# A change to a kernel

A Trainium2 kernel in raw Bass. Each change is traced through the code before it is run; then its result is given, and at the end why.

## The reference

~~~python
import numpy as np
import jax
import jax.numpy as jnp
def _softmax(x, axis=-1):
    return jax.nn.softmax(x, axis=axis)
def _gelu(x):
    return jax.nn.gelu(x, approximate=True)
def _silu(x):
    return jax.nn.silu(x)
def _sigmoid(x):
    return jax.nn.sigmoid(x)
def _layernorm(x, axis=-1, eps=1e-05):
    m = jnp.mean(x, axis=axis, keepdims=True)
    v = jnp.var(x, axis=axis, keepdims=True)
    return (x - m) / jnp.sqrt(v + eps)
def _scatter_add(tgt, idx, src, axis=0):
    return tgt.at[idx].add(src)
def _segment_sum(src, seg, n):
    return jax.ops.segment_sum(src, seg, n)
kernel_name = 'mk_seq_preln_d1_jaxref_r8_418462'
def setup_inputs(seed: int=0):
    np.random.seed(seed)
    _w = jnp.asarray
    def _L0_attn_setup():
        import jax, jax.numpy as jnp
        import numpy as np
        key = jax.random.key(seed)
        k1, k2, k3 = jax.random.split(key, 3)
        B, S, D, N = (2, 256, 128, 16)
        H = D // N
        x = jax.random.normal(k1, (B, S, D), dtype=jnp.float32)
        W_qkv = jax.random.normal(k2, (N, D, 3 * H), dtype=jnp.float32) / np.sqrt(D).astype(np.float32)
        W_out = jax.random.normal(k3, (N, H, D), dtype=jnp.float32) / np.sqrt(D).astype(np.float32)
        return {'x': x, 'W_qkv': W_qkv, 'W_out': W_out}
    _L0_attn_in = _L0_attn_setup()
    def _L0_ffn_setup():
        import jax, jax.numpy as jnp
        import numpy as np
        E, K = (8, 2)
        B, S, H, F = (2, 256, 128, 512)
        EPS = 1e-12
        def _expert_ffn(xf, Wi_e, bi_e, Wg_e, bg_e, Wo_e, bo_e, g_e, b_e):
            h = jax.nn.gelu(xf @ Wi_e + bi_e, approximate=False) * jax.nn.sigmoid(xf @ Wg_e + bg_e)
            r = xf + (h @ Wo_e + bo_e)
            mu = jnp.mean(r, axis=-1, keepdims=True)
            var = jnp.mean(jnp.square(r - mu), axis=-1, keepdims=True)
            return (r - mu) * jax.lax.rsqrt(var + EPS) * g_e + b_e
        key = jax.random.key(seed)
        ks = jax.random.split(key, 8)
        s = 0.02
        return {'x': jax.random.normal(ks[0], (B, S, H), jnp.float32), 'Wr': jax.random.normal(ks[1], (H, E), jnp.float32) * s, 'br': jnp.zeros((E,), jnp.float32), 'Wi': jax.random.normal(ks[2], (E, H, F), jnp.float32) * s, 'bi': jnp.zeros((E, F), jnp.float32), 'Wg': jax.random.normal(ks[3], (E, H, F), jnp.float32) * s, 'bg': jnp.zeros((E, F), jnp.float32), 'Wo': jax.random.normal(ks[4], (E, F, H), jnp.float32) * s, 'bo': jnp.zeros((E, H), jnp.float32), 'gamma': jnp.ones((E, H), jnp.float32), 'beta': jnp.zeros((E, H), jnp.float32)}
    _L0_ffn_in = _L0_ffn_setup()
    _d = {'L0_attn_x': _L0_attn_in['x'], 'L0_attn_W_qkv': _L0_attn_in['W_qkv'], 'L0_attn_W_out': _L0_attn_in['W_out'], 'L0_ffn_Wr': _L0_ffn_in['Wr'], 'L0_ffn_br': _L0_ffn_in['br'], 'L0_ffn_Wi': _L0_ffn_in['Wi'], 'L0_ffn_bi': _L0_ffn_in['bi'], 'L0_ffn_Wg': _L0_ffn_in['Wg'], 'L0_ffn_bg': _L0_ffn_in['bg'], 'L0_ffn_Wo': _L0_ffn_in['Wo'], 'L0_ffn_bo': _L0_ffn_in['bo'], 'L0_ffn_gamma': _L0_ffn_in['gamma'], 'L0_ffn_beta': _L0_ffn_in['beta']}
    _x0 = _d['L0_attn_x']
    _d['L0_attn_x'] = jax.random.normal(jax.random.fold_in(jax.random.key(seed), 1), (16, 512, 128), dtype=_x0.dtype)
    del _x0
    return _d
def reference(L0_attn_x, L0_attn_W_qkv, L0_attn_W_out, L0_ffn_Wr, L0_ffn_br, L0_ffn_Wi, L0_ffn_bi, L0_ffn_Wg, L0_ffn_bg, L0_ffn_Wo, L0_ffn_bo, L0_ffn_gamma, L0_ffn_beta):
    def _L0_attn_ref(x, W_qkv, W_out):
        import jax, jax.numpy as jnp
        import numpy as np
        B, S, D = x.shape
        head_dim = W_qkv.shape[-1] // 3
        qkv = jnp.einsum('bsd,ndh->bnsh', x, W_qkv)
        q, k, v = jnp.split(qkv, 3, axis=-1)
        scale = jnp.asarray(1.0 / np.sqrt(head_dim), dtype=x.dtype)
        attn = jnp.einsum('bnqh,bnkh->bnqk', q, k) * scale
        mask = jnp.asarray(-10000000000.0, dtype=x.dtype) * (1.0 - jnp.tril(jnp.ones((S, S), dtype=x.dtype)))
        attn = jax.nn.softmax(attn + mask, axis=-1)
        out = jnp.einsum('bnqk,bnkh->bnqh', attn, v)
        out = out.reshape(B, -1, S)
        return jnp.einsum('bds,nhd->bsd', out, W_out)
    def _L0_ffn_ref(x, Wr, br, Wi, bi, Wg, bg, Wo, bo, gamma, beta):
        import jax, jax.numpy as jnp
        import numpy as np
        E, K = (8, 2)
        B, S, H, F = (2, 256, 128, 512)
        EPS = 1e-12
        def _expert_ffn(xf, Wi_e, bi_e, Wg_e, bg_e, Wo_e, bo_e, g_e, b_e):
            h = jax.nn.gelu(xf @ Wi_e + bi_e, approximate=False) * jax.nn.sigmoid(xf @ Wg_e + bg_e)
            r = xf + (h @ Wo_e + bo_e)
            mu = jnp.mean(r, axis=-1, keepdims=True)
            var = jnp.mean(jnp.square(r - mu), axis=-1, keepdims=True)
            return (r - mu) * jax.lax.rsqrt(var + EPS) * g_e + b_e
        b, s, h = x.shape
        T = b * s
        xf = x.reshape(T, h)
        probs = jax.nn.softmax(xf @ Wr + br, axis=-1)
        topw, topi = jax.lax.top_k(probs, K)
        topw = topw / jnp.sum(topw, axis=-1, keepdims=True)
        c = jnp.zeros((T, E), x.dtype).at[jnp.arange(T)[:, None], topi].set(topw)
        y = jax.vmap(_expert_ffn, in_axes=(None, 0, 0, 0, 0, 0, 0, 0, 0))(xf, Wi, bi, Wg, bg, Wo, bo, gamma, beta)
        out = jnp.einsum('te,eth->th', c, y)
        return out.reshape(b, s, h)
    x = L0_attn_x
    x = x + _L0_attn_ref(_layernorm(x, axis=-1), L0_attn_W_qkv, L0_attn_W_out)
    x = x + _L0_ffn_ref(_layernorm(x, axis=-1), L0_ffn_Wr, L0_ffn_br, L0_ffn_Wi, L0_ffn_bi, L0_ffn_Wg, L0_ffn_bg, L0_ffn_Wo, L0_ffn_bo, L0_ffn_gamma, L0_ffn_beta)
    return x
_drawn_inputs = setup_inputs
def setup_inputs(seed=0):
    import zlib
    import numpy as np
    out = dict(_drawn_inputs(seed))
    spreads = {'L0_ffn_br': (0.0, 0.1),
     'L0_ffn_bi': (0.0, 0.8),
     'L0_ffn_bg': (0.0, 0.8),
     'L0_ffn_bo': (0.0, 0.34),
     'L0_ffn_gamma': (1.0, 0.2),
     'L0_ffn_beta': (0.0, 0.1)}
    factors = {'L0_ffn_Wi': 5.908, 'L0_ffn_Wg': 8.0, 'L0_ffn_Wo': 5.387}
    for name, (base, spread) in spreads.items():
        noise = np.random.default_rng([zlib.crc32(name.encode()), seed]).standard_normal(out[name].shape)
        drawn = base * np.exp(spread * noise) if base else spread * noise
        out[name] = jnp.asarray(drawn.astype(out[name].dtype))
    for name, factor in factors.items():
        out[name] = (out[name] * factor).astype(out[name].dtype)
    return out
~~~

## The kernel

This version passes the check below. Parts that the changes do not touch are left out, as marked.

~~~python
import concourse.bass as bass
from concourse import mybir
from contextlib import ExitStack
def attention_and_routed_experts(nc, x, w_qkv, w_out, wr, br, wi, bi, wg, bg, wo, bo, gamma, beta, out,
                                 BATCHES=16):
    F32, F32R, BF16, I32 = mybir.dt.float32, mybir.dt.float32r, mybir.dt.bfloat16, mybir.dt.int32
    ALU, ACT, AX = mybir.AluOpType, mybir.ActivationFunctionType, mybir.AxisListType
    B, S, D = x.shape
    NH, _, HD3 = w_qkv.shape
    HD = HD3 // 3
    E, _, F = wi.shape
    P = 128
    NT = S // P
    G = 4
    NG = NH // G
    GROUPS_ALL = BATCHES * NG
    R = 32
    TERMS = 3
    C = TERMS + 1
    MROW = TERMS
    SCALE = float(HD) ** -0.5
    LN_EPS, EXPERT_EPS = 1e-5, 1e-12
    MASK = -1e10
    ctx = ExitStack()
    with ctx:
        part = ctx
        def sb(name, shape, dt=F32):
            return part.enter_context(nc.sbuf_tensor(name, shape, dt))
        def pb(name, shape, dt=F32):
            return part.enter_context(nc.psum_tensor(name, shape, dt))
        def sem(name):
            return ctx.enter_context(nc.semaphore(name))
        TT = BATCHES * NT
        NTOK = TT * P
        BR = 2 * P
        REGION = NTOK + BR
        BLOCKS = NTOK * 2 // BR + E - 1
        LEAST = NTOK * 2 // BR
        SPARE = BLOCKS - LEAST
        ROW = D + 2
        FC = F // P
        BIG = 2.0 * E
        rows_d = nc.dram_tensor("rows_scratch", (E * REGION + SPARE * BR, ROW), F32).ap()
        y2_d = nc.dram_tensor("y2_scratch", (2 * NTOK + (E + SPARE) * BR + 1, D), F32).ap()
        q_d = nc.dram_tensor("q_scratch", (NH * HD, C, S), F32).ap()
        k_d = nc.dram_tensor("k_scratch", (NH * HD, C, S), F32).ap()
        max_d = nc.dram_tensor("max_scratch", (2, G, S), F32).ap()
        att_d = nc.dram_tensor("att_scratch", (2, 2, NH, S // HD, 4 * HD), F32).ap()
        ident = sb("ident", [P, P])
        ones_mat = sb("ones_mat", [P, P])
        identb = sb("identb", [P, P], BF16)
        maskneg = sb("maskneg", [P, P], BF16)
# ... lines 53 to 109 left out
        xn = sb("xn", [P, NT, D])
# ... lines 111 to 120 left out
        PT_OFF = [0, 512, 1024, 896]
        PT_COLS = 1280
# ... lines 123 to 130 left out
        sa = pb("sa", [P, 2, 2, S])
# ... lines 132 to 150 left out
        sa_written, sa_read = sem("sa_written"), sem("sa_read")
        maxT_written, maxT_done = sem("maxT_written"), sem("maxT_done")
        st_written, exp_done, masked = sem("st_written"), sem("exp_done"), sem("masked")
        pv_written, pv_read = sem("pv_written"), sem("pv_read")
        rden_done, rscale_done, on_done = sem("rden_done"), sem("rscale_done"), sem("on_done")
        on_stored = [sem(f"on_stored{k}") for k in range(2)]
        att_loaded, x1_done, rows_stored = sem("att_loaded"), sem("x1_done"), [sem(f"rows_stored{k}") for k in range(2)]
        r_const, r_chain = sem("r_const"), sem("r_chain")
        shifted_done, exp_ready, chosen_done = sem("shifted_done"), sem("exp_ready"), sem("chosen_done")
        rank_done, dest_done = sem("rank_done"), sem("dest_done")
        bias_zero, bias_loaded, ffn_loaded, b_up_done = (sem("bias_zero"), sem("bias_loaded"), sem("ffn_loaded"),
                                                         sem("b_up_done"))
        w_hi_done, w_lo_done = sem("w_hi_done"), sem("w_lo_done")
        pads_made, runs_done, pads_stored = sem("pads_made"), sem("runs_done"), sem("pads_stored")
        A_STEPS = ((3, (0, 1)), (3, (2, 3)), (2, (0, 1)), (2, (2, 3)), (1, (0, 1, 2, 3)), (0, (0, 1, 2, 3)))
        NA, NB_ = len(A_STEPS), 3 * G
        HEAD_OF = (2, 3, 0, 1)
        SLOT = {
            0: "SR A0 B0 a0 B1 PV0 A1 B2 Rc a1 B3 mT mE A2 B4 mW AR XL a2 B5 Rd A3 V B6 a3 B7 CM Re A4 B8 PV1 PV2 PV3 OT a4 B9 mR A5 B10 RC Rf a5 B11 ON",
            1: "SR A0 B0 a0 B1 PV0 out S0 A1 B2 a1 B3 mT mE A2 S1 B4 mW a2 B5 A3 S2 B6 a3 B7 ln2 A4 B8 S3 PV1 PV2 PV3 OT a4 B9 mR rs2 A5 B10 RC a5 B11 ON zn",
            2: "SR A0 B0 a0 B1 PV0 S4 A1 B2 a1 B3 mT mE A2 S5 B4 mW a2 B5 zT ln A3 S6 B6 a3 B7 A4 LG B8 S7 PV1 PV2 PV3 OT a4 B9 mR rs1 A5 B10 RC LGa a5 B11 ON xn",
            3: "SR A0 Ra B0 a0 B1 PV0 A1 B2 a1 B3 mT mE A2 EX B4 mW a2 B5 xT A3 Rb B6 a3 B7 Q A4 Ql B8 PV1 PV2 PV3 OT K a4 B9 mR A5 B10 RC Kl ST a5 B11 ON",
        }
        AHEAD = {"SR": 4, "A": 3, "a": 3, "mT": 2, "mE": 2, "mW": 2, "mR": 2, "B": 1, "PV": 0, "OT": 0, "RC": 0, "ON": 0}
        BATCH_OF = {"ln": 2, "rs1": 2, "xn": 2, "xT": 2, "Q": 2, "Ql": 2, "K": 2, "Kl": 2, "ST": 2, "V": 1, "XL": 0,
                    "AR": -1, "out": -1, "ln2": -1, "rs2": -1, "zn": -1, "zT": -1, "LG": -1, "LGa": -1,
                    "Ra": -1, "EX": -1, "Rb": -1, "Rc": -2, "Rd": -2, "CM": -2, "Re": -2, "Rf": -2, "S": -2}
        FIRST = "ln rs1 xn xT Q Ql K Kl ST SR0 SR1 SR2 SR3 V"
        ONCE = {-1: "WL8", 1: "SU0", 2: "SU1", 4: "SU2", 5: "SU3", 6: "WL0", 7: "WL1", 8: "WL2", 9: "WL3", 10: "WL4",
                11: "WL5", 12: "WL6", 13: "WL7"}
        LAST = """PD BU AR Rc- Rd- CM- Re- Rf- W0 W1 W2 out ln2 S0- rs2 zn S1- W3 W4 W5 W6 zT W7 W8 LG LGa S2- S3- Ra EX
                  S4- S5- Rb Rc Rd CM Re Rf S6- S7- RU S0 S1 S2 S3 S4 S5 S6 S7 TB W9 W10 W11 W12 W13 W14 W15"""
        def schedule():
            for token in FIRST.split():
                kind = token if token in BATCH_OF else token.rstrip("0123456789")
                yield kind, 0, int(token[len(kind):] or 0)
            for s in range(-3, GROUPS_ALL):
                if s in ONCE:
                    yield ONCE[s][:2], int(ONCE[s][2:]), 0
                for token in SLOT[s % NG].split():
                    kind = token if token in BATCH_OF else token.rstrip("0123456789")
                    if kind in AHEAD:
                        n = s + AHEAD[kind]
                        if 0 <= n < GROUPS_ALL and not (kind == "SR" and n < NG):
                            yield kind, int(token[len(kind):] or 0), n
                    else:
# ... lines 197 to 199 left out
        def tail():
            for token in LAST.split():
                name = token.rstrip("-")
                kind = name if name in BATCH_OF else name.rstrip("0123456789")
                yield kind, int(name[len(kind):] or 0), BATCHES - 1 - token.count("-")
        ORDER, TAIL = list(schedule()), list(tail())
        MISC_USERS = ("xT", "Q", "K", "V", "zT", "LG", "CM", "BU")
        MISC_ORDER = [(kind, n) for kind, _, n in ORDER + TAIL if kind in MISC_USERS]
        def misc_use(kind, b):
            return MISC_ORDER.index((kind, b)) + 1
        def load_attention(sp, n):
            for stored in on_stored:
                sp.wait_ge(stored, 16 * 2 * (n + 1))
            if n > 0:
                sp.wait_ge(x1_done, n)
            for mm in range(2):
                sp.dma_start(att[64 * mm:64 * mm + 64, :, :],
                             att_d[n % 2, mm, :, :, :].rearrange("n p f -> p n f")).then_inc(att_loaded, 16)
        def pool_sequence(pool, kind, k, n):
            if kind == "rs2":
                inverse_deviation(pool, n, var2_done, rstd2_done, rstd2)
            elif kind == "out":
# ... lines 222 to 224 left out
                pool.tensor_tensor(rows, rows, att[:, :, :].rearrange("p n (t m) -> p t n m", m=HD),
                                   ALU.add).then_inc(x1_done, 1)
            elif kind == "zn":
                if n >= 2:
                    pool.wait_ge(rows_stored[n % 2], 16 * 2 * NT * (n // 2))
                    pool.wait_ge(misc_written, misc_use("zT", n - 2))
                pool.wait_ge(nmean2_done, n + 1)
                normalise(pool, n, lambda i: xn2[:, n % 2, i, 0:D], lambda i: x_all[:, n * NT + i, :], rstd2_done,
                          rstd2, nmean2, ln2_done)
            elif kind == "S":
                pool.wait_ge(dest_done, n + 1)
                pool.indirect_dma_start(rows_d, bass.IndirectOffsetOnAxis(dest[:, n % 2, k:k + 1], 0),
                                        xn2[:, n % 2, k % NT, :], None).then_inc(rows_stored[n % 2], 16)
        def pe_sequence(pe, kind, k, n):
            if kind == "zT":
# ... lines 240 to 261 left out
        def act_sequence(act, kind, k, n):
            if kind == "zT":
                act.wait_ge(misc_written, misc_use("zT", n))
                nc.scalar.activation(xn2T[:, :], misc[:, :], ACT.Copy).then_inc(zT_done, 1)
            elif kind == "EX":
                act.wait_ge(shifted_done, n + 1)
                nc.scalar.activation(ex[:, :, :], shifted[:, :, :], ACT.Exp).then_inc(exp_ready, 1)
        def dve_sequence(dve, kind, k, n):
            V = nc.vector
            tiles = slice(n * NT, (n + 1) * NT)
            def over_e(ap):
                return ap.unsqueeze(2).broadcast_to([P, NT, E])
            ie = iota_e[:, :].unsqueeze(1).broadcast_to([P, NT, E])
            def largest(src, c):
                dve_link(dve, V.tensor_reduce(pm[:, :, c], src[:, :, :], AX.X, ALU.max))
            def choice(src, c, at):
                dve_link(dve, V.tensor_tensor(tmp[:, :, :], src[:, :, :], over_e(pm[:, :, c]), ALU.is_lt))
                dve_link(dve, V.scalar_tensor_tensor(tmp[:, :, :], tmp[:, :, :], BIG, ie, ALU.mult, ALU.add))
                dve_link(dve, V.tensor_reduce(at, tmp[:, :, :], AX.X, ALU.min))
                dve_link(dve, V.tensor_tensor(oh[:, c, :, :], ie, over_e(at), ALU.is_equal))
# ... lines 282 to 286 left out
            elif kind == "LGa":
                dve.wait_ge(misc_written, misc_use("LG", n))
                V.tensor_tensor(logits_all[:, tiles, :], misc[:, 0:NT * E].rearrange("p (i e) -> p i e", i=NT),
                                br_bc[:, :].unsqueeze(1).broadcast_to([P, NT, E]), ALU.add).then_inc(logits_done, 1)
            elif kind == "Ra":
                dve.wait_ge(logits_done, n + 1)
# ... lines 293 to 308 left out
            elif kind == "Rd":
                choice(pr2, 1, first[:, :])
                V.tensor_tensor(chosen[:, 0:NT, :], oh[:, 0, :, :], oh[:, 1, :, :], ALU.add).then_inc(chosen_done, 1)
            elif kind == "Re":
                dve_link(dve, V.tensor_tensor(sm[:, :], pm[:, :, 0], pm[:, :, 1], ALU.add))
# ... lines 314 to 316 left out
            elif kind == "Rf":
                at = region[:, :] if n == 0 else slot[:, (n - 1) % 2, NT, :]
                dve.wait_ge(misc_written, misc_use("CM", n))
                V.tensor_tensor(slot[:, n % 2, :, :], misc[:, 0:(NT + 1) * E].rearrange("p (t e) -> p t e", e=E),
                                at.unsqueeze(1).broadcast_to([P, NT + 1, E]), ALU.add).then_inc(rank_done, 1)
                dve.wait_ge(rank_done, n + 1)
                dve_link(dve, V.tensor_tensor(tmp2[:, :, :, :], oh[:, :, :, :],
# ... lines 324 to 329 left out
        def inverse_deviation(pool, b, var_done, rstd_done, rs_):
            pool.wait_ge(var_done, b + 1)
            pool.tensor_tensor(rs_[:, :], rs_[:, :], minus_half[:, 0:NT], ALU.pow).then_inc(rstd_done, 1)
        def normalise(pool, b, dst, src, rstd_done, rs_, nm_, ready):
            pool.wait_ge(rstd_done, b + 1)
            for i in range(NT):
                last = pool.tensor_scalar(dst(i), src(i), nm_[:, i:i + 1], rs_[:, i:i + 1], ALU.add, ALU.mult)
            last.then_inc(ready, 1)
        def misc_free(pe, kind, b):
            at = misc_use(kind, b) - 1
            if at:
                before, b_ = MISC_ORDER[at - 1]
                done, count = {"xT": (xT_done, b_ + 1), "Q": (lo_done, 2 * b_ + 1), "K": (lo_done, 2 * b_ + 2),
                               "V": (vaug_done, b_ + 1), "zT": (zT_done, b_ + 1), "LG": (logits_done, b_ + 1),
                               "CM": (rank_done, b_ + 1), "BU": (b_up_done, 1)}[before]
                pe.wait_ge(done, count)
        def transposes(src):
            for i in range(NT):
                last = nc.tensor.transpose(misc[:, i * P:(i + 1) * P], src(i), ident[:, :])
            last.then_inc(misc_written, 1)
        count = {"chain": 0, "const": 0}
        made = {}
        def dve_link(dve, ins):
            count["chain"] += 1
            ins.then_inc(r_chain, 1)
            dve.wait_ge(r_chain, count["chain"])
        def statistics(dve, src, st_, mv_, rs_, nm_, nmean_done, var_done):
            V = nc.vector
            for i in range(NT):
                last = V.bn_stats(st_[:, i, :], src(i))
            dve_link(dve, last)
            for i in range(NT):
                last = V.bn_aggr(mv_[:, i, :], st_[:, i, :])
            dve_link(dve, last)
            V.tensor_scalar(rs_[:, :], mv_[:, :, 1], LN_EPS, None, ALU.add).then_inc(var_done, 1)
            V.tensor_scalar(nm_[:, :], mv_[:, :, 0], -1.0, None, ALU.mult).then_inc(nmean_done, 1)
        def pool_const(pool, ins):
            count["const"] += 1
            ins.then_inc(r_const, 1)
            pool.wait_ge(r_const, count["const"])
        def pool_iota(pool, dst, pattern, base, per_partition):
            width = 1
            for _, size in pattern:
                width *= size
            pool_const(pool, pool.iota(iota_i[:, 0:width], pattern=pattern, base=base, channel_multiplier=per_partition))
            pool_const(pool, pool.tensor_copy(dst, iota_i[:, 0:width]))
        attention.close()
        part = ctx
        w_hi = [sb(n, [P, E * F], F32R) for n in ("wi_hi", "wg_hi")]
        wo_sb = sb("wo_sb", [P, E * FC * D])
        route = part = ExitStack()
        pads = sb("pads", [P, E + SPARE, 2, ROW])
        pad_id = sb("pad_id", [P, E + SPARE, 2], I32)
        one_e = sb("one_e", [P, E])
        counts = sb("counts", [P, E])
        counts_i = sb("counts_i", [P, E], I32)
        ntile = sb("ntile", [P, E])
        tend = sb("tend", [P, E])
        offset = sb("offset", [P, E + 1])
        step_ = sb("step", [P, E])
        passed = sb("passed", [P, BLOCKS, E])
        start_f = sb("start_f", [P, BLOCKS])
        block = route.enter_context(nc.Block())
        @block.sync
        def _(sp):
            def load_row(b):
                sp.dma_start(x_row[:, :, :], x[b, :, :].rearrange("(i p) d -> p i d", p=P)).then_inc(x_loaded, 16)
            def stack(b):
                if b > 0:
                    for g in range(NG):
                        sp.wait_ge(stacked[g], 16 * (1 + G) * b)
                else:
                    sp.wait_ge(rows_filled, 32)
                for half, (hi, lo, to, hi_rows, lo_row) in enumerate(((q_hi, q_lo, q_d, slice(0, 3, 2), 1),
                                                                      (k_hi, k_lo, k_d, slice(0, 2), 2))):
                    sp.wait_ge(hi_done, 2 * b + half + 1)
                    sp.wait_ge(lo_done, 2 * b + half + 1)
                    sp.dma_start(to[:, hi_rows, :], hi[:, :].bitcast(F32).unsqueeze(1).broadcast_to([P, 2, S]))\
                        .then_inc(qk_stored, 16)
                    sp.dma_start(to[:, lo_row, :], lo[:, :].bitcast(F32)).then_inc(qk_stored, 16)
            def load_group(n):
# ... lines 411 to 428 left out
            sp.dma_start(wr_sb[:, :], wr).then_inc(w_loaded, 16)
            sp.dma_start(br_bc[:, :], br.rearrange("(a e) -> a e", a=1).broadcast_to([P, E])).then_inc(w_loaded, 16)
            sp.wait_ge(lo_filled, 1)
            for fill, to in ((q_lo, q_d), (k_lo, k_d)):
# ... lines 433 to 500 left out
        def _(pool):
            n_ = 0
            def c_(ins):
                nonlocal n_
                n_ += 1
                ins.then_inc(const_a, 1)
                pool.wait_ge(const_a, n_)
# ... lines 508 to 548 left out
            for kind, k, n in ORDER:
# ... lines 550 to 554 left out
                elif kind == "xn":
                    if n > 0:
                        pool.wait_ge(misc_written, misc_use("xT", n - 1))
                    pool.wait_ge(nmean1_done, n + 1)
                    normalise(pool, n, lambda i: xn[:, i, :], lambda i: x_row[:, i, :], rstd1_done, rstd, nmean,
# ... lines 560 to 571 left out
                elif kind == "ON":
# ... lines 573 to 582 left out
                    pool.tensor_tensor(o_n[:, n % 2, :, :, :], by_m[:, :, 0:HD, :],
                                       r_scale[:, :, :].unsqueeze(2).broadcast_to([P, 2, HD, HD]),
                                       ALU.mult).then_inc(on_done, 1)
            for kind, k, n in TAIL:
                pool_sequence(pool, kind, k, n)
                if kind == "PD":
# ... lines 589 to 591 left out
                              channel_multiplier=2).then_inc(pads_made, 1)
                    pool.wait_ge(pads_made, 2)
                    pool.tensor_copy(pads[:, :, :, D], pad_id[:, :, :])
                    pool.memset(pads[:, :, :, D + 1], -1.0).then_inc(pads_made, 1)
        @block.tensor
        def _(pe):
            def a_step(n, s, bank):
                (i, heads), g = A_STEPS[s], n % NG
                if bank == 0:
                    if s == 0:
                        pe.wait_ge(stacked[g], 16 * (1 + G) * (n // NG + 1))
                    if n > 0 or s >= 2:
                        pe.wait_ge(sa_read, NA * n + s - 1)
                width = max(2 * P, P * (i + 1))
                each = len(heads) // 2
                for h in range(each):
                    nc.tensor.matmul(sa[:, s % 2, bank, h * 2 * P:h * 2 * P + width], q_stack[:, g, i * P:(i + 1) * P],
                                     k_pad[:, G * g + heads[bank * each + h], 0:width], start=True, stop=True)
                diagonal = sa[:, s % 2, bank, :].rearrange("p (e k) -> p e k", e=each)[:, :, i * P:(i + 1) * P]
                last = nc.tensor.matmul(diagonal, identb[:, :], maskneg[:, :].unsqueeze(1).broadcast_to([P, each, P]),
                                        start=False, stop=True, skip_group_check=True)
                if bank == 1:
                    last.then_inc(sa_written, 1)
            def b_step(n, t):
                third, j, g = t // G, HEAD_OF[t % G], n % NG
                if t == 0:
                    pe.wait_ge(max_landed[g], 16 * (n // NG + 1))
                if n == 0 and t == 0:
                    pe.wait_ge(wsum_done, 1)
                if n > 0 or t >= 2:
                    pe.wait_ge(exp_done, NB_ * n + t - 1)
                for kk, at, w in ([(0, 0, 512)], [(1, 0, 384)], [(3, 0, 256), (2, 256, 256)])[third]:
                    last = nc.tensor.matmul(st[:, t % 2, at:at + w], k_pad[:, G * g + j, kk * P:(kk + 1) * P],
                                            q_stack[:, g, S - w:S], start=True, stop=True)
                last.then_inc(st_written, 1)
            def pv_part(n, kk):
                b, g = n // NG, n % NG
                if kk < 3:
                    pe.wait_ge(masked, NB_ * n + G * (kk + 1))
                if kk == 0:
                    pe.wait_ge(vaug_done, b + 1)
                    pe.wait_ge(pv_read, n)
                for j in range(G):
                    w = S - kk * P
                    last = nc.tensor.matmul(pv[R * j:R * j + R, kk * P:S], v_aug[:, b % 2, kk, G * g + j, :],
                                            probs[:, n % 2, j, PT_OFF[kk]:PT_OFF[kk] + w],
                                            start=(kk == 0), stop=True, skip_group_check=True)
                if kk == NT - 1:
                    last.then_inc(pv_written, 1)
            pe.wait_ge(consts, 1)
            pe.wait_ge(w_loaded, 16 * 6)
            nc.tensor.matmul(st[:, 0, 0:D], ones_mat[:, :], wout[:, :], start=True, stop=True).then_inc(wsum_written, 1)
            for kind, k, n in ORDER:
                pe_sequence(pe, kind, k, n)
# ... lines 646 to 660 left out
                elif kind in ("Q", "K"):
                    misc_free(pe, kind, n)
                    pe.wait_ge(xT_done, n + 1)
                    nc.tensor.matmul(misc[:, :], (wq if kind == "Q" else wk)[:, :], xnT[:, :],
                                     start=True, stop=True).then_inc(misc_written, 1)
                elif kind == "V":
                    misc_free(pe, "V", n)
# ... lines 668 to 679 left out
        def _(act):
            act.wait_ge(consts, 1)
            nc.scalar.activation(act_first[:, :], minus_half[:, 0:1], ACT.Exp)
            for kind, k, n in ORDER:
                act_sequence(act, kind, k, n)
                if kind == "xT":
                    act.wait_ge(misc_written, misc_use("xT", n))
                    if n > 0:
                        act.wait_ge(misc_written, misc_use("V", n - 1))
                    nc.scalar.activation(xnT[:, :], misc[:, :], ACT.Copy).then_inc(xT_done, 1)
                elif kind in ("Q", "K"):
                    if kind == "Q" and n > 0:
                        act.wait_ge(qk_stored, 16 * 4 * n)
                    act.wait_ge(misc_written, misc_use(kind, n))
                    dst, scale = (q_hi, SCALE) if kind == "Q" else (k_hi, 1.0)
                    nc.scalar.activation(dst[:, :], misc[:, :], ACT.Copy, scale=scale).then_inc(hi_done, 1)
                elif kind == "V":
                    act.wait_ge(misc_written, misc_use("V", n))
                    if n >= 2:
                        act.wait_ge(pv_written, NG * (n - 1))
                    else:
                        act.wait_ge(v_zero, 2)
                    nc.scalar.activation(v_aug[:, n % 2, :, :, 0:HD],
                                         misc[:, :].rearrange("p (i n h) -> p i n h", i=NT, h=HD),
                                         ACT.Copy).then_inc(vaug_done, 1)
                    if n == 0:
                        act.wait_ge(wsum_written, 1)
                        for j in range(G):
                            rows = slice(R * j, R * j + R)
                            src = st[rows, 0, 0:D].rearrange("p (g j m) -> p g j m", g=NG, j=G)[:, :, j, :]
                            for mm in range(2):
                                last = nc.scalar.activation(wsum[rows, :, mm, :], src, ACT.Copy)
                        last.then_inc(wsum_done, 1)
                elif kind == "B":
                    third, j = k // G, HEAD_OF[k % G]
                    if k == 0 and n >= 2:
                        act.wait_ge(pv_written, n - 1)
                    act.wait_ge(st_written, NB_ * n + k + 1)
                    lo, w, at = ((0, 512, 0), (512, 384, 0), (896, 384, 128))[third]
                    nc.scalar.activation(probs[:, n % 2, j, lo:lo + w], st[:, k % 2, at:at + w],
                                         ACT.Exp).then_inc(exp_done, 1)
            for kind, k, n in TAIL:
                act_sequence(act, kind, k, n)
                if kind == "W":
                    e, m = k // 2, k % 2
                    act.wait_ge(ffn_loaded, 16 * 2 * E)
                    act.wait_ge(pv_written, GROUPS_ALL)
                    nc.scalar.activation(w_hi[m][:, e * F:(e + 1) * F], w_lo[m][:, e * F:(e + 1) * F].bitcast(F32),
                                         ACT.Copy).then_inc(w_hi_done, 1)
        @block.vector
        def _(dve):
            V = nc.vector
            V.memset(q_lo[:, :].bitcast(F32), 0.0)
            V.memset(k_lo[:, :].bitcast(F32), 1.0).then_inc(lo_filled, 1)
            for kind, k, n in ORDER:
# ... lines 735 to 744 left out
                elif kind in ("Ql", "Kl"):
                    hi, lo, scale = (q_hi, q_lo, SCALE) if kind == "Ql" else (k_hi, k_lo, 1.0)
                    if n == 0:
                        dve.wait_ge(rows_filled, 32)
                    dve.wait_ge(hi_done, 2 * n + (1 if kind == "Ql" else 2))
                    V.scalar_tensor_tensor(lo[:, :], misc[:, :], scale, hi[:, :].bitcast(F32),
                                           ALU.mult, ALU.subtract).then_inc(lo_done, 1)
                elif kind == "a":
# ... lines 753 to 755 left out
                    V.tensor_reduce(neg_max[:, n % 2, heads[0]:heads[-1] + 1, i], scores[:, :, 0:(i + 1) * P],
                                    AX.X, ALU.max, negate=True).then_inc(sa_read, 1)
                elif kind == "mE":
                    dve.wait_ge(maxT_written, n + 1)
                    if n + 1 < GROUPS_ALL:
                        dve.wait_ge(sa_written, NA * (n + 1) + 3)
                    if n >= 2:
                        dve.wait_ge(max_stored, 16 * (n - 1))
                    V.tensor_copy(neg_maxT[:, n % 2, :], sa[0:G * NT, 0, 1, S - P:S]).then_inc(maxT_done, 1)
                elif kind == "OT":
                    dve.wait_ge(pv_written, n + 1)
# ... lines 767 to 775 left out
            for kind, k, n in TAIL:
                dve_sequence(dve, kind, k, n)
                if kind == "BU":
                    dve.wait_ge(misc_written, misc_use("BU", n))
                    V.tensor_scalar(b_up[:, 0, :], misc[:, 0:E * FC], 1.0, None, ALU.mult)
                    V.tensor_scalar(b_up[:, 1, :], misc[:, E * FC:2 * E * FC], 0.5, None, ALU.mult).then_inc(b_up_done, 1)
                    dve.wait_ge(pv_written, GROUPS_ALL)
                    V.memset(one_e[:, :], 1.0)
# ... lines 784 to 815 left out
        experts = part = ExitStack()
        UNROLL = 8
        NX, NR = 8, 4
        NY = 4
# ... lines 820 to 827 left out
        hid = sb("hid", [P, 2, FC, BR])
        res = sb("res", [P, NR, 2, D])
        st6 = sb("st6", [P, 2, 2, 6])
        mean_var = sb("mean_var", [P, NR, 2, 2])
        inv_dev = sb("inv_dev", [P, NR, 2])
        z = sb("z", [P, NR, 2, D])
        up = pb("up", [P, 4, F])
        y_ps = [pb(f"y_ps{h}", [P, D]) for h in range(2)]
        xt_ps = pb("xt_ps", [P, BR])
        gb_ps = misc[:, 0:2 * D]
        gathered = [sem(f"gathered{u}") for u in range(NX)]
        scattered = [sem(f"scattered{u}") for u in range(NR)]
        xt_written, xhi_done, xlo_done = sem("xt_written"), sem("xhi_done"), sem("xlo_done")
        wi_copied, wg_copied = sem("wi_copied"), sem("wg_copied")
        up_written, up_read = sem("up_written"), sem("up_read")
        hid_done, gb_written = sem("hid_done"), sem("gb_written")
        y_written, res_done, ve_done, dev_done = sem("y_written"), sem("res_done"), sem("ve_done"), sem("dev_done")
        z_done, x_chain, z_chain = sem("z_done"), sem("x_chain"), sem("z_chain")
        comb_loaded = [sem(f"comb_loaded{u}") for u in range(NY)]
        comb_done, c_chain, out_stored = sem("comb_done"), sem("c_chain"), sem("out_stored")
        block = experts.enter_context(nc.Block())
        def rounds(s, n, each):
            return each * (s // n + 1)
        def stages(eng, stage_fns):
            most = max(lag for lag, _ in stage_fns)
            def step(s, u):
                for lag, fn in stage_fns:
                    if isinstance(s, int) and not 0 <= s - lag < BLOCKS:
                        continue
                    fn(s - lag, (u - lag) % UNROLL)
            least = min(lag for lag, _ in stage_fns)
            for s in range(least, BLOCKS + most):
                step(s, s % UNROLL)
        def expert_registers(eng, name):
            regs = [eng.alloc_register(f"{name}_expert{u}") for u in range(UNROLL)]
            def load(s, u):
                eng.reg_load(regs[u], expert[0:1, bass.ds(s, 1)])
            return load, lambda u: eng.snap(regs[u], min_val=0, max_val=E - 1)
        def before(s, n):
            return isinstance(s, int) and s < n
        @block.sync
        def _(sp):
            regs = [sp.alloc_register(f"sp_row{u}") for u in range(UNROLL)]
            for s in range(BLOCKS):
                u = s % NX
                sp.reg_load(regs[u], row_start[0:1, s:s + 1])
                at = sp.snap(regs[u], min_val=0, max_val=E * REGION + (SPARE - 1) * BR)
                if s >= NX:
                    sp.wait_ge(res_done, s - NX + 1)
                sp.dma_start(xg[:, u, :, :], rows_d[bass.ds(at, BR), :].rearrange("(p h) d -> p h d", h=2))\
                    .then_inc(gathered[u], 16)
        @block.gpsimd
        def _(pool):
            def deviation(s, u):
                pool.wait_ge(ve_done, s + 1)
                r = u % NR
                pool.tensor_tensor(inv_dev[:, r, :], inv_dev[:, r, :], minus_half[:, 0:2],
                                   ALU.pow).then_inc(dev_done, 1)
            def scatter(s, u):
                pool.wait_ge(z_done, s + 1)
                for h in range(2):
                    pool.indirect_dma_start(y2_d, bass.IndirectOffsetOnAxis(to_row[:, u, h:h + 1], 0),
                                            z[:, u % NR, h, :], None).then_inc(scattered[u % NR], 16)
            stages(pool, [(2, deviation), (3, scatter)])
            for r in range(NR):
                pool.wait_ge(scattered[r], rounds(BLOCKS - 1 - (BLOCKS - 1 - r) % NR, NR, 32))
        @block.tensor
        def _(pe):
            load_expert, expert_of = expert_registers(pe, "pe")
            def transpose_x(s, u):
                pe.wait_ge(gathered[u], rounds(s, NX, 16))
                if not before(s, 1):
                    pe.wait_ge(xlo_done, s)
                for h in range(2):
                    last = nc.tensor.transpose(xt_ps[:, h * P:(h + 1) * P], xg[:, u, h, 0:D], ident[:, :])
                last.then_inc(xt_written, 1)
            def up_projections(s, u):
                b2 = u % 2
                pe.wait_ge(wi_copied, s + 1)
                pe.wait_ge(wg_copied, s + 1)
                pe.wait_ge(xlo_done, s + 1)
                pe.wait_ge(xhi_done, s + 1)
                for bank in range(4):
                    m = bank % 2
                    if not before(s, 1):
                        pe.wait_ge(up_read, 4 * s + (bank - 3))
                    for half in range(2):
                        c = 2 * (bank // 2) + half
                        hi = w_cur[:, b2, 2 * m, c * P:(c + 1) * P]
                        lo = w_cur[:, b2, 2 * m + 1, c * P:(c + 1) * P]
                        dst = up[:, bank, half * BR:(half + 1) * BR]
                        nc.tensor.matmul(dst, lo, xt_hi[:, b2, :], start=True, stop=False)
                        nc.tensor.matmul(dst, hi, xt_lo[:, b2, :], start=False, stop=False)
                        last = nc.tensor.matmul(dst, hi, xt_hi[:, b2, :], start=False, stop=True)
                    last.then_inc(up_written, 1)
            def down(s, u):
                e = expert_of(u)
                pe.wait_ge(hid_done, 2 * s + 2)
                if not before(s, 1):
                    pe.wait_ge(res_done, s)
                for h in range(2):
                    nc.tensor.matmul(y_ps[h][:, :], b_sel[:, bass.ds(e * P, P)], b_stack[:, 0:D],
                                     start=True, stop=False)
                    for c in range(FC):
                        last = nc.tensor.matmul(y_ps[h][:, :], hid[:, u % 2, c, h * P:(h + 1) * P],
                                                wo_sb[:, bass.ds(e * (FC * D) + c * D, D)],
                                                start=False, stop=(c == FC - 1))
                last.then_inc(y_written, 1)
            def gamma_beta(s, u):
                e = expert_of(u)
                if not before(s, 1):
                    pe.wait_ge(z_done, s)
                nc.tensor.matmul(gb_ps, b_sel[:, bass.ds(e * P, P)], b_stack[:, D:3 * D],
                                 start=True, stop=True).then_inc(gb_written, 1)
            stages(pe, [(0, up_projections), (0, load_expert), (1, down), (-2, transpose_x), (2, gamma_beta)])
        @block.scalar
        def _(act):
            load_expert, expert_of = expert_registers(act, "act")
            def copy_weights(s, u):
                e = expert_of(u)
                if not before(s, 2):
                    act.wait_ge(up_written, 4 * s - 4)
                nc.scalar.activation(w_cur[:, u % 2, 0, :], w_hi[0][:, bass.ds(e * F, F)], ACT.Copy)
                nc.scalar.activation(w_cur[:, u % 2, 1, :], w_lo[0][:, bass.ds(e * F, F)],
                                     ACT.Copy).then_inc(wi_copied, 1)
            def activations(s, u):
                if not before(s, 2):
                    act.wait_ge(hid_done, 2 * s - 2)
                for bank in range(4):
                    m = bank % 2
                    act.wait_ge(up_written, 4 * s + (bank + 1))
                    for half in range(2):
                        c = 2 * (bank // 2) + half
                        src = up[:, bank, half * BR:(half + 1) * BR]
                        bias = b_cur[:, u % 2, m, c:c + 1]
                        if m == 0:
                            last = nc.scalar.activation(gelu[:, u % 2, c, :], src, ACT.Gelu, bias=bias)
                        else:
                            last = nc.scalar.activation(gate[:, u % 2, c, :], src, ACT.Tanh, bias=bias, scale=0.5)
                    last.then_inc(up_read, 1)
            def high_x(s, u):
                act.wait_ge(xt_written, s + 1)
                if not before(s, 2):
                    act.wait_ge(up_written, 4 * s - 4)
                nc.scalar.activation(xt_hi[:, u % 2, :], xt_ps[:, :], ACT.Copy).then_inc(xhi_done, 1)
            stages(act, [(-1, copy_weights), (0, activations), (-2, load_expert), (-2, high_x)])
        @block.vector
        def _(dve):
            V = nc.vector
            load_expert, expert_of = expert_registers(dve, "dve")
            def copy_weights(s, u):
                e = expert_of(u)
                if not before(s, 2):
                    dve.wait_ge(up_read, 4 * s - 4)
                V.tensor_copy(b_cur[:, u % 2, :, :], b_up[:, :, bass.ds(e * FC, FC)])
                V.tensor_copy(w_cur[:, u % 2, 2, :], w_hi[1][:, bass.ds(e * F, F)])
                V.tensor_copy(w_cur[:, u % 2, 3, :], w_lo[1][:, bass.ds(e * F, F)]).then_inc(wg_copied, 1)
            def product(s, u):
                if not before(s, 2):
                    dve.wait_ge(y_written, s - 1)
                for half in range(2):
                    dve.wait_ge(up_read, 4 * s + (2 * half + 2))
                    c = slice(2 * half, 2 * half + 2)
                    V.scalar_tensor_tensor(hid[:, u % 2, c, :], gate[:, u % 2, c, :], 1.0, gelu[:, u % 2, c, :],
                                           ALU.add, ALU.mult).then_inc(hid_done, 1)
            def low_x(s, u):
                dve.wait_ge(xhi_done, s + 1)
                if not before(s, 2):
                    dve.wait_ge(up_written, 4 * s - 4)
                V.tensor_tensor(xt_lo[:, u % 2, :], xt_ps[:, :], xt_hi[:, u % 2, :].bitcast(F32),
                                ALU.subtract).then_inc(xlo_done, 1)
            def residual(s, u):
                dve.wait_ge(gathered[u], rounds(s, NX, 16))
                if s >= NX:
                    dve.wait_ge(scattered[u % NR], rounds(s - NX, NR, 32))
                V.scalar_tensor_tensor(to_row[:, u, :], xg[:, u, :, D + 1], expert_f[:, s:s + 1], xg[:, u, :, D],
                                       ALU.not_equal, ALU.add)
                dve.wait_ge(y_written, s + 1)
                for h in range(2):
                    last = V.scalar_tensor_tensor(res[:, u % NR, h, :], y_ps[h][:, :], 0.5, xg[:, u, h, 0:D],
                                                  ALU.mult, ALU.add)
                last.then_inc(res_done, 1)
            def statistics(s, u):
                dve.wait_ge(res_done, s + 1)
                for h in range(2):
                    last = V.bn_stats(st6[:, u % 2, h, :], res[:, u % NR, h, :])
                last.then_inc(x_chain, 1)
            def mean_and_variance(s, u):
                dve.wait_ge(x_chain, 2 * s + 1)
                for h in range(2):
                    last = V.bn_aggr(mean_var[:, u % NR, h, :], st6[:, u % 2, h, :])
                last.then_inc(x_chain, 1)
            def add_epsilon(s, u):
                dve.wait_ge(x_chain, 2 * s + 2)
                V.tensor_scalar(inv_dev[:, u % NR, :], mean_var[:, u % NR, :, 1], EXPERT_EPS, None, ALU.add)\
                    .then_inc(ve_done, 1)
            def scale(s, u):
                r = u % NR
                if s >= NR:
                    dve.wait_ge(scattered[r], rounds(s - NR, NR, 32))
                dve.wait_ge(gb_written, s + 1)
                for h in range(2):
                    last = V.scalar_tensor_tensor(z[:, r, h, :], res[:, r, h, :], mean_var[:, r, h, 0:1],
                                                  gb_ps[:, 0:D], ALU.subtract, ALU.mult)
                last.then_inc(z_chain, 1)
            def shift(s, u):
                r = u % NR
                dve.wait_ge(z_chain, s + 1)
                dve.wait_ge(dev_done, s + 1)
                for h in range(2):
                    last = V.scalar_tensor_tensor(z[:, r, h, :], z[:, r, h, :], inv_dev[:, r, h:h + 1],
                                                  gb_ps[:, D:2 * D], ALU.mult, ALU.add)
                last.then_inc(z_done, 1)
# ... lines 1041 to 1047 left out
        GROUPS = TT // NT
        @block2.sync
        def _(sp):
            y2_v = y2_d[0:2 * NTOK, :].rearrange("(g p i c) d -> g p i (c d)", p=P, i=NT, c=2)
            for g in range(GROUPS):
                if g >= NY:
                    sp.wait_ge(comb_done, g - NY + 1)
                sp.dma_start(y2[:, g % NY, :, :], y2_v[g, :, :, :]).then_inc(comb_loaded[g % NY], 16)
        @block2.scalar
        def _(act):
            out_v = out.rearrange("b (p t) d -> b p t d", t=NT)
            for g in range(GROUPS):
                act.wait_ge(comb_done, g + 1)
                act.dma_start(out_v[g, :, :, :], x_all[:, g * NT:(g + 1) * NT, :]).then_inc(out_stored, 16)
            act.wait_ge(out_stored, 16 * GROUPS)
        @block2.vector
        def _(dve):
            for g in range(GROUPS):
                dve.wait_ge(comb_loaded[g % NY], 16 * (g // NY + 1))
                for c in range(2):
                    for t in range(g * NT, (g + 1) * NT):
                        last = nc.vector.scalar_tensor_tensor(
                            x_all[:, t, :], y2[:, g % NY, t % NT, c * D:(c + 1) * D], weight[:, t, c:c + 1],
                            x_all[:, t, :], ALU.mult, ALU.add)
                    if c == 0:
                        last.then_inc(c_chain, 1)
                        dve.wait_ge(c_chain, g + 1)
                last.then_inc(comb_done, 1)
_INS = ["L0_attn_x", "L0_attn_W_qkv", "L0_attn_W_out", "L0_ffn_Wr", "L0_ffn_br", "L0_ffn_Wi", "L0_ffn_bi",
        "L0_ffn_Wg", "L0_ffn_bg", "L0_ffn_Wo", "L0_ffn_bo", "L0_ffn_gamma", "L0_ffn_beta"]
def kernel(**inputs):
# ... lines 1079 to 1084 left out
    for name in _INS:
        a = _np.ascontiguousarray(inputs[name])
        arrays[name] = a
        args.append(nc.dram_tensor(name, a.shape, _mybir.dt.from_np(a.dtype), kind="ExternalInput").ap())
    shape = arrays["L0_attn_x"].shape
    out = nc.dram_tensor("out", shape, _mybir.dt.float32, kind="ExternalOutput").ap()
# ... lines 1091 to 1094 left out
~~~

## The check

Each version is built for the chip and then run in the instruction-level simulator with its race detector on. The run must end, and the outputs must be finite and agree with the reference within bounds. A version can fail by a data race, a semaphore race, a deadlock, NaN or inf, wrong values, a read of memory that it has not written, or a refusal by the build. The simulator fills memory that was never written with NaN and refuses most reads of bytes that still belong to an earlier tile.

## Change 1, to the kernel above

~~~diff
--- before.py
+++ after.py
@@ -887,7 +887,7 @@
                 pool.wait_ge(z_done, s + 1)
                 for h in range(2):
                     pool.indirect_dma_start(y2_d, bass.IndirectOffsetOnAxis(to_row[:, u, h:h + 1], 0),
-                                            z[:, u % NR, h, :], None).then_inc(scattered[u % NR], 16)
+                                            z[:, u % NR, h, :], None, compute_op=ALU.add).then_inc(scattered[u % NR], 16)
             stages(pool, [(2, deviation), (3, scatter)])
             for r in range(NR):
                 pool.wait_ge(scattered[r], rounds(BLOCKS - 1 - (BLOCKS - 1 - r) % NR, NR, 32))
~~~

### Trace

1. The diff has one hunk, in `scatter` of the experts block on the gpsimd queue. The `indirect_dma_start` into `y2_d` gains `compute_op=ALU.add`. Touched: destination `y2_d` (DRAM scratch, fp32, 2*NTOK + (E+SPARE)*BR + 1 rows of D), source `z[:, u % NR, h, :]`, offsets `to_row[:, u, h:h + 1]`, semaphores `scattered[u % NR]`. Shapes, counts and waits stay.

2. Is the operation legal for this queue? Accumulate during a DMA is tied to the software descriptor path, and the issuer is `pool`, so that is the right engine. Source and destination are both fp32, so no cast is involved. The offset form is the same as in the unchanged line. No build refusal follows from the printed lines.

3. Does the semaphore arithmetic still hold? For s=0, u=0, two DMAs add 32 to `scattered[0]`. For s=4, they add 32 more, giving 64. `scale` at s=4 waits for `rounds(0, 4, 32)` = 32, and only then overwrites `z[:, 0]`. At a middle trip, s=40, it waits for `rounds(36, 4, 32)` = 320, the total from s=0,4,...,36, which is 10 trips. BATCHES=16, NT=4, TT=64, NTOK=8192, BR=256 give BLOCKS = 64+7 = 71. The final s=70 uses slot 2, with trips 2..70, 18 in number; the tail wait for r=2 is `rounds(70, 4, 32)` = 32*18 = 576. Unchanged and consistent, with no new waiting cycle.

4. What does each scatter now read? An accumulating DMA reads its destination and writes it back later. The plain form needed only `z` and `to_row`; the new form also needs the previous contents of each addressed row of `y2_d`. So the first reader of `y2_d` is now the scatter at s=0, h=0, and not the load in `block2`.

5. Who writes `y2_d` before s=0? It is declared by `nc.dram_tensor("y2_scratch", ...)` with no kind and no initial value. The printed writers are the two scatters per block, and the printed reader is `y2_v = y2_d[0:2 * NTOK, :]`. The sync experts block writes only `xg`. The `TAIL` pool code shows `PD` filling `pads`, an SBUF tile; `pads_stored` names stores of pads, while `rows_d` is the scratch holding rows of width ROW = D+2 = 130, a width that does not match `y2_d`'s 128. Parts of `pool_sequence`, `dve_sequence`, `kernel` and the block bodies are left out; no printed semaphore names a fill of `y2_d`, and none of the experts engines waits for one before scattering.

6. Could the previous contents be harmless zeros? DRAM scratch that was never written holds NaN in the simulator. NaN + z = NaN for every element, whatever finite value `shift` produced. Each token-choice row 0..2*NTOK-1 = 0..16383 receives one contribution, so one add onto NaN leaves NaN in it.

7. Could two accumulates meet on one row, giving a race before that? Real rows carry an id in `xg[:, u, :, D]`, with `not_equal` giving 0 for the block's own expert. Pads carry -1.0 in column D+1, so 1 is added to their id, which explains the extra `+ 1` row of `y2_d`. The `iota` base and pattern for `pad_id` are left out. The size (E+SPARE)*BR equals one id per pad element of `pads`, P*(E+SPARE)*2, which suggests distinct rows. If a repeat existed between blocks fewer than four apart, the plain scatters would already be two unordered writes to it. No collision is shown.

8. Follow the NaN on. The pool waits for all scatters at its end, then `block2.sync` loads `y2[:, g % NY]` from `y2_v`. For g=0, DVE computes `x_all = y2 * weight + x_all` for c=0 and c=1 with NaN in `y2`, so `x_all[:, 0:4, :]` becomes NaN. The same happens at g=15. `out` receives it through `act.dma_start`. No select or clamp stands between.

9. Weighing: queue legality and the counts close, and a row collision has no support. The read of unwritten `y2_d` occurs at the first scatter on every schedule. It surfaces as NaN from the fill in rows and then outputs; a simulator complaint phrased as an unwritten read is the nearest alternative, since the cause is the same. A plain wrong-value result would need finite nonzero stale memory, which the fill excludes. The forecast is failure by NaN.

Verdict before the run: it produces NaN or inf (chance of passing: 4 in 100).

### Result

The version produced NaN or inf.

~~~text
NonfiniteError: y2_scratch has 131072 nan elements, 100%
~~~

## Trying a fix

Steps 5, 6 and 8 found it. The 131072 elements are one group of `y2_v`, P * NT * 2 * D = 128 * 4 * 2 * 128, and 100% are NaN because `compute_op=ALU.add` adds onto unfilled `y2_scratch`. Zeros must land in every row before the first scatter.

~~~diff
--- before.py
+++ after.py
@@ -846,4 +846,5 @@
         comb_loaded = [sem(f"comb_loaded{u}") for u in range(NY)]
         comb_done, c_chain, out_stored = sem("comb_done"), sem("c_chain"), sem("out_stored")
+        y2_blank, y2_zeroed = sem("y2_blank"), sem("y2_zeroed")
         block = experts.enter_context(nc.Block())
         def rounds(s, n, each):
@@ -869,4 +870,9 @@
         def _(sp):
             regs = [sp.alloc_register(f"sp_row{u}") for u in range(UNROLL)]
+            y2_rows = 2 * NTOK + (E + SPARE) * BR
+            sp.wait_ge(y2_blank, 1)
+            sp.dma_start(y2_d[0:y2_rows, :].rearrange("(p n) d -> p n d", p=P),
+                         z[:, 0, 0, :].unsqueeze(1).broadcast_to([P, y2_rows // P, D])).then_inc(y2_zeroed, 16)
+            sp.dma_start(y2_d[y2_rows:y2_rows + 1, :], z[0:1, 0, 0, :]).then_inc(y2_zeroed, 16)
             for s in range(BLOCKS):
                 u = s % NX
@@ -889,4 +895,6 @@
                     pool.indirect_dma_start(y2_d, bass.IndirectOffsetOnAxis(to_row[:, u, h:h + 1], 0),
                                             z[:, u % NR, h, :], None, compute_op=ALU.add).then_inc(scattered[u % NR], 16)
+            pool.memset(z[:, 0, 0, :], 0.0).then_inc(y2_blank, 1)
+            pool.wait_ge(y2_zeroed, 32)
             stages(pool, [(2, deviation), (3, scatter)])
             for r in range(NR):
@@ -1023,4 +1031,6 @@
                     .then_inc(ve_done, 1)
             def scale(s, u):
+                if before(s, 1):
+                    dve.wait_ge(y2_zeroed, 32)
                 r = u % NR
                 if s >= NR:
~~~

Two stores cover 20224 rows plus the last one, and `pool` waits for their full 32 before any accumulate. `scale` waits for the same 32 before it overwrites the zero source in `z`, so no new tile is needed. The waits run pool, sync, then pool and DVE, without a cycle. The remaining risk is the shape of the broadcast store, which does not seem likely. Chance of passing: 80 in 100.

The patched version passed the check.

The run confirms that zeroing `y2_d` and waiting for the full 32 cures the fault with the accumulate kept; the patched version was not run on a chip. "Zeros must land in every row" is too wide: only rows that `to_row` addresses and `y2_v` reads back need them. The wait stands wider than it must: `deviation` at s=0 also waits, though it does not need to. No run tested the last-row store or the wait in `scale` alone.

## Why change 1 failed

The deciding rule is on the Trainium skill's DMA page: an accumulating DMA reads its destination and writes it later. So the start value is whatever the destination holds, and here nothing had been written there. Before the change the same waits and indices sufficed, because a plain write never uses old contents. On hardware (not run) whatever the scratch held would be added to each result, which is wrong unless it held zeros.

The trace in hindsight. The forecast was right, and steps 4 to 6 decided it. Recounted: BLOCKS = 64 + 7 = 71, the waits 320 and 576, and 128*15*2 = 3840 pad rows all hold. Step 5 rested on left-out lines for the absence of a fill; the patched version, which adds a fill and passes, bears that reading out. Step 8 follows NaN into `x_all` and `out`, but the message names only the scratch, so that part was not seen in a run. Step 7's distinct pad rows rested on a size match with the `iota` arguments left out. The passing run with accumulates reported no race between them, but it does not print the indices.

To carry over. When a plain DMA write is turned into an accumulating one, check who initialises every destination row before the first add, since the accumulate reads it.
